# Building the one-hot matrices of the SAGE layers on the Scalar engine, through absolute offsets in SBUF, in place of the Vector engine comparison against an iota held in PSUM

A Trainium2 kernel in raw Bass, reviewed for correctness before it was run.

## The reference

~~~python
import numpy as np
import jax
import jax.numpy as jnp
def _softmax(x, axis=-1):
    return jax.nn.softmax(x, axis=axis)
def _gelu(x):
    return jax.nn.gelu(x, approximate=True)
def _silu(x):
    return jax.nn.silu(x)
def _sigmoid(x):
    return jax.nn.sigmoid(x)
def _layernorm(x, axis=-1, eps=1e-05):
    m = jnp.mean(x, axis=axis, keepdims=True)
    v = jnp.var(x, axis=axis, keepdims=True)
    return (x - m) / jnp.sqrt(v + eps)
def _scatter_add(tgt, idx, src, axis=0):
    return tgt.at[idx].add(src)
def _segment_sum(src, seg, n):
    return jax.ops.segment_sum(src, seg, n)
kernel_name = 'mk_gnn_resnorm_d2_gnn_r8_07e23e'
def setup_inputs(seed: int=0):
    np.random.seed(seed)
    _w = jnp.asarray
    def _rec_inputs():
        import jax
        import jax.numpy as jnp
        _gk = jax.random.key(seed)
        x = -0.000202 + 1 * jax.random.normal(jax.random.fold_in(_gk, 1), (6250, 128), jnp.float32)
        src = jax.random.randint(jax.random.fold_in(_gk, 2), (100000,), 0, 6250, jnp.int32)
        dst = jnp.minimum((6250 * jax.random.uniform(jax.random.fold_in(_gk, 3), (100000,)) ** 2.0).astype(jnp.int32), 49999)
        _o = jnp.argsort(dst, stable=True)
        src = src[_o]
        dst = dst[_o]
        edge_attr_16 = 0.00028786 + 0.999816 * jax.random.normal(jax.random.fold_in(_gk, 11), (100000, 16), jnp.float32)
        return (x, src, dst, edge_attr_16)
    x, src, dst, edge_attr_16 = _rec_inputs()
    def _L0_gnn_setup():
        import jax, jax.numpy as jnp
        import numpy as np
        N_NODES = 6250
        N_EDGES = 100000
        HIDDEN = 128
        N_LAYERS = 3
        def _sage_layer(x, src, dst, Wl_i, bl_i, Wr_i):
            msg = x[src]
            agg = jax.ops.segment_sum(msg, dst, num_segments=N_NODES)
            cnt = jax.ops.segment_sum(jnp.ones((src.shape[0],), x.dtype), dst, num_segments=N_NODES)
            mean = agg / jnp.clip(cnt, 1.0)[:, None]
            return mean @ Wl_i + bl_i + x @ Wr_i
        key = jax.random.key(seed)
        ks = jax.random.split(key, 6)
        x = jax.random.normal(ks[0], (N_NODES, HIDDEN), dtype=jnp.float32)
        edge_index = jax.random.randint(ks[1], (2, N_EDGES), 0, N_NODES, dtype=jnp.int64)
        scale = 1.0 / np.sqrt(HIDDEN)
        Wl = jax.random.normal(ks[2], (N_LAYERS, HIDDEN, HIDDEN), dtype=jnp.float32) * scale
        bl = jax.random.normal(ks[3], (N_LAYERS, HIDDEN), dtype=jnp.float32) * scale
        Wr = jax.random.normal(ks[4], (N_LAYERS, HIDDEN, HIDDEN), dtype=jnp.float32) * scale
        return {'x': x, 'edge_index': edge_index, 'Wl': Wl, 'bl': bl, 'Wr': Wr}
    _L0_gnn_all = _L0_gnn_setup()
    _L0_gnn_in = {k: v for k, v in _L0_gnn_all.items() if k in ('Wl', 'bl', 'Wr')}
    del _L0_gnn_all
    def _L1_gnn_setup():
        import jax, jax.numpy as jnp
        import numpy as np
        N, F, ED, E = (2500, 128, 16, 75000)
        EPS = 1e-05
        key = jax.random.key(seed)
        ks = jax.random.split(key, 8)
        x = jax.random.normal(ks[0], (N, F), dtype=jnp.float32)
        edge_index = jax.random.randint(ks[1], (2, E), 0, N, dtype=jnp.int64)
        edge_attr = jax.random.normal(ks[2], (E, ED), dtype=jnp.float32)
        zdim = 2 * F + ED
        sc = 1.0 / np.sqrt(zdim)
        Wf = jax.random.uniform(ks[3], (F, zdim), jnp.float32, -sc, sc)
        bf = jax.random.uniform(ks[4], (F,), jnp.float32, -sc, sc)
        Ws = jax.random.uniform(ks[5], (F, zdim), jnp.float32, -sc, sc)
        bs = jax.random.uniform(ks[6], (F,), jnp.float32, -sc, sc)
        bn_gamma = jnp.ones((F,), jnp.float32)
        bn_beta = jnp.zeros((F,), jnp.float32)
        ln_gamma = jnp.ones((F,), jnp.float32)
        ln_beta = jnp.zeros((F,), jnp.float32)
        return {'x': x, 'edge_index': edge_index, 'edge_attr': edge_attr, 'Wf': Wf, 'bf': bf, 'Ws': Ws, 'bs': bs, 'bn_gamma': bn_gamma, 'bn_beta': bn_beta, 'ln_gamma': ln_gamma, 'ln_beta': ln_beta}
    _L1_gnn_all = _L1_gnn_setup()
    _L1_gnn_in = {k: v for k, v in _L1_gnn_all.items() if k in ('Wf', 'bf', 'Ws', 'bs', 'bn_gamma', 'bn_beta', 'ln_gamma', 'ln_beta')}
    del _L1_gnn_all
    return {'x': x, 'src': src, 'dst': dst, 'edge_attr_16': edge_attr_16, 'L0_gnn_Wl': _L0_gnn_in['Wl'], 'L0_gnn_bl': _L0_gnn_in['bl'], 'L0_gnn_Wr': _L0_gnn_in['Wr'], 'L1_gnn_Wf': _L1_gnn_in['Wf'], 'L1_gnn_bf': _L1_gnn_in['bf'], 'L1_gnn_Ws': _L1_gnn_in['Ws'], 'L1_gnn_bs': _L1_gnn_in['bs'], 'L1_gnn_bn_gamma': _L1_gnn_in['bn_gamma'], 'L1_gnn_bn_beta': _L1_gnn_in['bn_beta'], 'L1_gnn_ln_gamma': _L1_gnn_in['ln_gamma'], 'L1_gnn_ln_beta': _L1_gnn_in['ln_beta']}
def reference(x, src, dst, edge_attr_16, L0_gnn_Wl, L0_gnn_bl, L0_gnn_Wr, L1_gnn_Wf, L1_gnn_bf, L1_gnn_Ws, L1_gnn_bs, L1_gnn_bn_gamma, L1_gnn_bn_beta, L1_gnn_ln_gamma, L1_gnn_ln_beta):
    import jax
    import jax.numpy as jnp
    def _L0_gnn_ref(x, edge_index, Wl, bl, Wr):
        import jax, jax.numpy as jnp
        import numpy as np
        N_NODES = 6250
        N_EDGES = 100000
        HIDDEN = 128
        N_LAYERS = 3
        def _sage_layer(x, src, dst, Wl_i, bl_i, Wr_i):
            msg = x[src]
            agg = jax.ops.segment_sum(msg, dst, num_segments=N_NODES)
            cnt = jax.ops.segment_sum(jnp.ones((src.shape[0],), x.dtype), dst, num_segments=N_NODES)
            mean = agg / jnp.clip(cnt, 1.0)[:, None]
            return mean @ Wl_i + bl_i + x @ Wr_i
        src, dst = (edge_index[0], edge_index[1])
        h = x
        for i in range(N_LAYERS):
            h = _sage_layer(h, src, dst, Wl[i], bl[i], Wr[i])
            if i < N_LAYERS - 1:
                h = jax.nn.relu(h)
        return h
    def _L1_gnn_ref(x, edge_index, edge_attr, Wf, bf, Ws, bs, bn_gamma, bn_beta, ln_gamma, ln_beta):
        import jax, jax.numpy as jnp
        import numpy as np
        N, F, ED, E = (2500, 128, 16, 75000)
        EPS = 1e-05
        n = x.shape[0]
        src, dst = (edge_index[0], edge_index[1])
        z = jnp.concatenate([x[dst], x[src], edge_attr], axis=-1)
        msg = jax.nn.sigmoid(z @ Wf.T + bf) * jax.nn.softplus(z @ Ws.T + bs)
        agg = jax.ops.segment_sum(msg, dst, num_segments=n)
        mu_b = agg.mean(axis=0)
        var_b = agg.var(axis=0)
        agg = (agg - mu_b) * jax.lax.rsqrt(var_b + EPS) * bn_gamma + bn_beta
        h = agg + x
        mu = h.mean(axis=-1, keepdims=True)
        var = h.var(axis=-1, keepdims=True)
        h = (h - mu) * jax.lax.rsqrt(var + EPS) * ln_gamma + ln_beta
        h = jax.nn.relu(h)
        return h + x
    edge_index = jnp.stack([src, dst])
    x = _layernorm(x + _L0_gnn_ref(x, edge_index, L0_gnn_Wl, L0_gnn_bl, L0_gnn_Wr), axis=-1)
    x = _layernorm(x + _L1_gnn_ref(x, edge_index, edge_attr_16, L1_gnn_Wf, L1_gnn_bf, L1_gnn_Ws, L1_gnn_bs, L1_gnn_bn_gamma, L1_gnn_bn_beta, L1_gnn_ln_gamma, L1_gnn_ln_beta), axis=-1)
    return x
_drawn_inputs = setup_inputs
def setup_inputs(seed=0):
    import zlib
    import numpy as np
    out = dict(_drawn_inputs(seed))
    spreads = {'L1_gnn_bn_gamma': (1.0, 0.535),
     'L1_gnn_bn_beta': (0.0, 0.275),
     'L1_gnn_ln_gamma': (1.0, 0.2),
     'L1_gnn_ln_beta': (0.0, 0.318)}
    factors = {'edge_attr_16': 8.0, 'L1_gnn_bf': 64.0, 'L1_gnn_bs': 64.0}
    for name, (base, spread) in spreads.items():
        noise = np.random.default_rng([zlib.crc32(name.encode()), seed]).standard_normal(out[name].shape)
        drawn = base * np.exp(spread * noise) if base else spread * noise
        out[name] = jnp.asarray(drawn.astype(out[name].dtype))
    for name, factor in factors.items():
        out[name] = (out[name] * factor).astype(out[name].dtype)
    return out
~~~

## The kernel before

This version passed the check below.

Parts that the change does not touch are left out, as marked.

~~~python
import concourse.bass as bass
from concourse import mybir
from concourse.alu_op_type import AluOpType as ALU
from contextlib import ExitStack
P = 128
N = 6250
E = 100000
F = 128
ED = 16
NW = -(-N // P)
NP = NW * P
NT = -(-E // P)
EP = NT * P
G = 4
UB = 16
GB = UB // G
NS = -(-(NT + NW - 1) // UB) * UB
NG = NS // G
NC = -(-NS // P)
CW = 7
NCH = NW // CW
FA = F + 1
SU = 32
SG = 8
SQ = SU // SG
NSG = NS // SG
SW = SG + 1
EA_TURNS = 23
EA_C = EP * ED // P // EA_TURNS
EA_GROUPS = [(0, 0), (0, 1), (0, 2), (1, 0), (1, 1), (1, 2), (2, 0), (2, 1)]
PAD = 1 << 20
EPS = 1e-5
assert EP * ED == P * EA_TURNS * EA_C and EA_TURNS + 1 < NS // SU and NS % SU == 0
assert NW == CW * NCH and EP == P * NT
def build_gnn(nc, x, xT, src, dst, ea, eaT, w0, bl, blT, w1, we, b1, bn, out):
    f32, i32, bf16 = mybir.dt.float32, mybir.dt.int32, mybir.dt.bfloat16
    ACT = mybir.ActivationFunctionType
    X = mybir.AxisListType.X
    ctx = ExitStack()
    with ctx:
        def sb(name, shape, dt=f32):
            return ctx.enter_context(nc.sbuf_tensor(name, shape, dt))
        def sem(name):
            return ctx.enter_context(nc.semaphore(name))
        def dram(name, shape, dt=f32):
            return nc.dram_tensor(name, shape, dt).ap()
# ... lines 47 to 62 left out
        res = pq[:, r_off:2 * r_off]
        dlo = sb("dlo", [P, NC * P])
        srcs = sb("srcs", [P, NC * P], i32)
        regs = sb("regs", [1, 4 * NC * P + NSG], i32)
        xT_sb = acc[:, 0:NW * F]
        zero = sb("zero", [P, 1])
        iota = sb("iota", [P, P])
        ident = sb("ident", [P, P])
        ones = sb("ones", [P, P])
        mask = sb("mask", [P, P])
        w0_sb = sb("w0_sb", [P, 3, 2 * F])
        w1_sb = sb("w1_sb", [P, 4 * F])
        we_sb = sb("we_sb", [ED, 2 * F])
        we_part = sb("we_part", [ED, 3, 2 * F], bf16)
        we_rows = sb("we_rows", [P, 2 * F], bf16)
        blT_sb = sb("blT_sb", [P, 3])
        bl2 = sb("bl2", [P, F])
        b1_sb = sb("b1_sb", [P, 2 * F])
        bn_sb = sb("bn_sb", [P, 4, F])
        inv = sb("inv", [P, NW])
        cnt = sb("cnt", [P, NW])
        gath = sb("gath", [P, SU * FA])
        msg = gath[:, :].rearrange("p (u f) -> p u f", f=FA)
        qg = gath[:, 0:UB * 2 * F].rearrange("p (g t f) -> p g t f", t=G, f=2 * F)
        idx = sb("idx", [P, SU], i32)
        work = sb("work", [P, 9728])
        hr = work[:, 0:896].rearrange("p (u f) -> p u f", f=F)
        hT = work[:, 896:1792].rearrange("p (u f) -> p u f", f=F)
        Y_STAGE, Q_STAGE = 1792, 1792
        oh8 = work[:, 6272:6272 + 2 * SG * P].rearrange("p (h u f) -> p h u f", h=2, f=P)
        tmp = work[:, 3584:4480].rearrange("p (u f) -> p u f", f=F)
        tmp2 = work[:, 4480:5376].rearrange("p (u f) -> p u f", f=F)
        x1c = work[:, 5376:6272].rearrange("p (u f) -> p u f", f=F)
        oh = work[:, 0:2048].rearrange("p (g t f) -> p g t f", g=GB, t=G)
        ohT = work[:, 2048:3072].rearrange("p (g t f) -> p g t f", g=2, t=G)
        pre = work[:, 3072:5120].rearrange("p (g t f) -> p g t f", g=2, t=G)
        lg = work[:, 5120:7168].rearrange("p (g t f) -> p g t f", g=2, t=G)
        sg = work[:, 7168:7680].rearrange("p (t f) -> p t f", t=G)
        sp_ = work[:, 7680:8192].rearrange("p (t f) -> p t f", t=G)
        mm = work[:, 8192:9216].rearrange("p (g t f) -> p g t f", g=2, t=G)
        ea_sb = sb("ea_sb", [P, UB, P], bf16)
        mean = sb("mean", [P, F])
        bscale = sb("bscale", [P, F])
        small = sb("small", [P, 4, F])
        st6 = sb("st6", [P, CW, 6])
        mv = sb("mv", [P, CW, 2])
        ve = sb("ve", [P, CW])
        rs = sb("rs", [P, CW])
        rt = sb("rt", [P, CW])
# ... lines 112 to 125 left out
        junk = part(NT)
        d_win = work[:, 5376:5376 + NT // 2].bitcast(bf16)
        d_rows = part(NC * P, i32)
        s_rows = part(NC * P, i32)
# ... lines 130 to 135 left out
        NB = NW + 1
# ... lines 137 to 140 left out
        tabf = sb("tabf", [P, 5, NC])
        tabi = sb("tabi", [P, 5, NC], i32)
        kcol8 = sb("kcol8", [P, NC])
        kint = sb("kint", [P, NC], i32)
        zero16 = sb("zero16", [1, 3 * FA], bf16)
        flag = sb("flag", [P, 1], i32)
        tri = sb("tri", [P, P])
        fd = sb("fd", [P, 1], i32)
        fs = sb("fs", [P, 1], i32)
        fe = sb("fe", [P, ED])
        fhi = sb("fhi", [P, 1], i32)
        fpos = sb("fpos", [P, 1], i32)
        fcol = sb("fcol", [P, 4])
        f_oh = sb("f_oh", [P, 52])
        f_tmp = sb("f_tmp", [P, 52])
        f_base = sb("f_base", [P, 52])
        ps = ctx.enter_context(nc.psum_tensor("ps", [P, 8, 512], f32))
        ps_flat = ps[:, :, :].rearrange("p b f -> p (b f)")
        iota_ps = ps[:, 7, 3 * P:4 * P]
        def ps_sums(h):
            return ps[:, 3 * h:3 * h + 3, 0:3 * FA]
        ps_prod = ps[:, 0:4, :].rearrange("p b (h f) -> p (b h) f", h=2)
        ps_tr = ps[:, 4:8, :].rearrange("p b (h f) -> p (b h) f", h=4)
        ps_pre = ps[:, 0:4, :].rearrange("p (g b) (h f) -> p g (b h) f", g=2, h=2)
        ps_ohT = ps[:, 4:6, :].rearrange("p g (t f) -> p g t f", t=G)
        ps_agg = ps[:, 6:8, :].rearrange("p g (t f) -> p g t f", t=G)
        names = """const loads dnat w0_in xT_first xT_rest y_written products dve cnt S
            tki tab tab_back idx_given idx_sorted ea_sorted rows rowsf rows_tr dlo_ready srcs_ready
            fl f_onehot f_rank f_pos f_scattered f_done
            idx_ready onehots added_groups summed_groups iota_put h_ready h_transposed h_copied
            prod_act prod_dve var_z rs_z coef_z x1_ready x1_tr x1_copied x1_prod p_done q_staged q_written x_kept acc_clear
            ea_in ea_1 ea_r1 ea_2 ea_r2 ea_3 ea_written ea_free we_split we_in
            qi oh1 oh_tr oh_copied pre_ready added absd expd logd diffd sigd spd msgd agg
            agg_added bn_sum bn_sq sq_ready sq_used cen_ready bv_var bv_rs
            passed y_free q_free o_free f_free h_scaled var_a rs_a coef_a normed_a a_used var_b rs_b coef_b o_ready o_written ones_col"""
        s = {n: sem("s_" + n) for n in names.split()}
        s_msg = [sem(f"s_msg{u}") for u in range(SU)]
        s_qg = [sem(f"s_qg{g}") for g in range(GB)]
        s_ea = [sem(f"s_ea{g}") for g in range(GB)]
        LOADS = 8
        FROM_ONE = ("products", "prod_act", "prod_dve", "h_copied", "x1_copied", "x1_prod", "h_transposed", "x1_tr", "x_kept", "o_ready", "ea_free", "spd", "msgd", "diffd", "y_free", "o_free", "f_free")
        block = ctx.enter_context(nc.Block())
        def alone(engine):
            engine.sem_inc(s["passed"], 1)
        PAIRS = [(0, 1), (2, 3), (4, 5), (6,)]
        QUADS = [(0, 1, 2, 3), (4, 5, 6)]
        XT_PARTS = [(0, 2), (2, NCH)]
        P_BANKS = (0, 1, 6, 7)
        def y_staged(slot, w=0, n=CW):
            return work[:, bass.ds(slot * (CW * F) + (Y_STAGE + w * F), n * F)].rearrange("p (u f) -> p u f", f=F)
        def q_staged(slot, w=0, n=CW):
            return work[:, bass.ds(slot * (CW * 2 * F) + (Q_STAGE + w * 2 * F), n * 2 * F)]\
                .rearrange("p (u f) -> p u f", f=2 * F)
        def chunk(t, it, n):
            return t[:, bass.ds(it * (CW * n), CW * n)].rearrange("p (u f) -> p u f", f=n)
        @block.sync
        def _(sp):
            for name, slots in (("summed_groups", SQ), ("added_groups", 2), ("p_done", 4), ("q_free", 2), ("q_staged", 2), ("pre_ready", GB),
                                ("added", GB), ("oh_copied", 2), ("agg", GB), ("agg_added", 2 * G)):
                sp.sem_inc(s[name], slots)
# ... lines 201 to 314 left out
        def _(pool):
            gp = nc.gpsimd
            gp.memset(ones[:, :], 1.0).then_inc(s["const"], 1)
            gp.memset(ident[:, :], 0.0).then_inc(s["const"], 1)
            gp.memset(tri[:, :], 1.0).then_inc(s["const"], 1)
            gp.memset(mask[:, :], 1.0).then_inc(s["const"], 1)
            gp.memset(msg[:, :, F:FA], 1.0).then_inc(s["ones_col"], 1)
            gp.iota(iota[:, :], pattern=[[1, P]], base=0, channel_multiplier=0,
                    allow_small_or_imprecise_dtypes=True).then_inc(s["const"], 1)
            gp.iota(kcol[:, :], pattern=[[P, NC]], base=0, channel_multiplier=1,
                    allow_small_or_imprecise_dtypes=True).then_inc(s["const"], 1)
            pool.wait_ge(s["const"], 6)
            gp.affine_select(out=ident[:, :], in_=ident[:, :], compare_op=ALU.not_equal, fill=1.0, base=0,
# ... lines 328 to 334 left out
            with pool.If(unsorted > 0):
                with pool.Fori(0, NT) as t:
                    pool.wait_ge(s["f_pos"], t + 1)
                    alone(pool)
                    off = bass.IndirectOffsetOnAxis(ap=fpos[:, 0:1], axis=0)
                    pool.indirect_dma_start(fb_dst, off, fd[:, :], None).then_inc(s["f_scattered"], 16)
                    pool.indirect_dma_start(fb_src, off, fs[:, :], None).then_inc(s["f_scattered"], 16)
                    pool.indirect_dma_start(fb_ea, off, fe[:, :], None).then_inc(s["f_scattered"], 16)
                    pool.wait_ge(s["f_scattered"], (t + 1) * 48)
                    pool.sem_inc(s["f_free"], 1)
                pool.wait_ge(s["idx_sorted"], 32)
            pool.wait_ge(s["idx_given"], 32)
            for c in range(NC):
                off = bass.IndirectOffsetOnAxis(ap=tki[:, c:c + 1], axis=0)
                pool.indirect_dma_start(d_rows[:, c * P:(c + 1) * P], None, dst_sorted, off).then_inc(s["rows"], 16)
                pool.indirect_dma_start(s_rows[:, c * P:(c + 1) * P], None, src_sorted, off).then_inc(s["rows"], 16)
            def sage_gathers(layer):
                pool.wait_ge(s["y_written"], (layer + 1) * (NCH * 16))
                alone(pool)
                with pool.Fori(0, NS // SU) as it:
                    for q in range(SQ):
                        pool.wait_ge(s["idx_ready"], layer * NSG + it * SQ + q + 1)
                        alone(pool)
                        for u in range(q * SG, (q + 1) * SG):
                            pool.indirect_dma_start(
                                msg[:, u, 0:F], None, y_dram,
                                bass.IndirectOffsetOnAxis(ap=idx[:, u:u + 1], axis=0)).then_inc(s_msg[u], 16)
            with pool.Fori(0, 2) as layer:
                sage_gathers(layer)
# ... lines 364 to 379 left out
            with pool.Fori(0, NCH) as it:
                hc, xc = chunk(cen, it, F), chunk(x_sb, it, F)
                gp.tensor_tensor(hc, hc, bscale[:, :].unsqueeze(1).to_broadcast([P, CW, F]), ALU.mult)\
                    .then_inc(s["h_scaled"], 1)
                pool.wait_ge(s["h_scaled"], it * 4 + 1)
                alone(pool)
                gp.tensor_tensor(hc, hc, bn_sb[:, 1, :].unsqueeze(1).to_broadcast([P, CW, F]), ALU.add)\
                    .then_inc(s["h_scaled"], 1)
                pool.wait_ge(s["h_scaled"], it * 4 + 2)
                alone(pool)
                gp.tensor_tensor(hc, hc, xc, ALU.add).then_inc(s["h_scaled"], 1)
                pool.wait_ge(s["h_scaled"], it * 4 + 3)
                alone(pool)
                gp.tensor_tensor(xc, xc, xc, ALU.add).then_inc(s["h_scaled"], 1)
        @block.tensor
        def _(pe):
            te = nc.tensor
            pe.wait_ge(s["w0_in"], 16)
            for it in range(NCH):
# ... lines 399 to 401 left out
                for b, wins in enumerate(PAIRS):
                    for u in wins:
                        w = it * CW + u
                        last = te.matmul(ps_prod[:, u, :], lhsT=xT_sb[:, w * P:(w + 1) * P], rhs=w0_sb[:, 0, :],
                                         start=True, stop=True)
                    last.then_inc(s["products"], 1)
                if it == NCH // 2:
                    pe.wait_ge(s["const"], 9)
                    pe.wait_ge(s["cnt"], 1)
                    te.matmul(ps[:, 6, 0:NB + 1], lhsT=ones[:, :], rhs=sch[:, 0, 0:NB + 1], start=True, stop=True)\
                        .then_inc(s["S"], 1)
            pe.wait_ge(s["loads"], LOADS * 16)
            pe.wait_ge(s["tki"], 1)
            unsorted = pe.value_load(flag[0:1, 0:1], min_val=0, max_val=P)
            with pe.If(unsorted > 0):
                with pe.Fori(0, NT) as t:
                    pe.wait_ge(s["f_onehot"], t + 1)
                    te.matmul(ps[:, 6, 0:NB], lhsT=tri[:, :], rhs=f_oh[:, 0:NB], start=True, stop=True)
                    te.matmul(ps[:, 7, 0:NB], lhsT=ones[:, :], rhs=f_oh[:, 0:NB], start=True, stop=True)\
                        .then_inc(s["f_rank"], 1)
            pe.wait_ge(s["rowsf"], 1)
            te.matmul(iota_ps, lhsT=ident[:, :], rhs=iota[:, :], start=True, stop=True).then_inc(s["iota_put"], 1)
            for c in range(2 * NC):
                rows, slot = (d_rowsf, c) if c < NC else (s_rowsf, c - NC + 8)
                last = te.transpose(ps_tr[:, slot, :], rows[:, c % NC * P:(c % NC + 1) * P], ident[:, :])
            last.then_inc(s["rows_tr"], 1)
            pe.wait_ge(s["ones_col"], 1)
            pe.wait_ge(s["tab_back"], 112)
            g_regs = [pe.alloc_register(f"pe_s{u}") for u in range(SG)]
            def sage_sums(layer):
                pe.wait_ge(s["prod_act"], (layer + 1) * (NCH * 2) + 1)
                pe.wait_ge(s["prod_dve"], (layer + 1) * (NCH * 2) + 1)
                alone(pe)
                with pe.Fori(0, NS // SU) as it:
                    for q in range(SQ):
                        group = layer * NSG + it * SQ + q
                        pe.reg_load(g_regs, regs[0:1, bass.ds(it * SU + (q * SG + 3 * NC * P), SG)])
                        places = [pe.snap(r, min_val=0, max_val=2 * 512 + 2 * FA) for r in g_regs]
                        pe.wait_ge(s["added_groups"], group + 1)
                        for b in range(3):
                            te.matmul(ps[:, 3 * (q % 2) + b, 0:3 * FA], lhsT=zero16[:, 0:P], rhs=zero16[:, :],
                                      start=True, stop=False)
                        pe.wait_ge(s["onehots"], group + 1)
                        for i in range(SG):
                            u = q * SG + i
                            pe.wait_ge(s_msg[u], layer * (NS // SU * 16) + (it + 1) * 16)
                            last = te.matmul(ps_flat[:, bass.ds(places[i] + q % 2 * (3 * 512), FA)],
                                             lhsT=oh8[:, q % 2, i, :], rhs=msg[:, u, :], start=False, stop=False)
                        for b in range(3):
                            last = te.matmul(ps[:, 3 * (q % 2) + b, 0:1], lhsT=zero16[:, 0:P], rhs=zero16[:, 0:1],
                                             start=False, stop=True)
                        last.then_inc(s["summed_groups"], 1)
            def sage_layer(layer):
                sage_sums(layer)
                pe.wait_ge(s["added_groups"], (layer + 1) * NSG + 2)
                alone(pe)
                with pe.Fori(0, NCH) as it:
                    c = layer * NCH + it
                    for k, wins in enumerate(QUADS):
                        pe.wait_ge(s["h_ready"], c * CW + wins[-1] + 1)
                        pe.wait_ge(s["h_copied"], c * 2 + 1)
                        for u in wins:
                            last = te.transpose(ps_tr[:, u, :], hr[:, u, :], ident[:, :])
                        last.then_inc(s["h_transposed"], 1)
                    for b, wins in enumerate(PAIRS):
                        pe.wait_ge(s["h_copied"], c * 2 + b // 2 + 1 + 1)
                        pe.wait_ge(s["prod_dve"] if b % 2 else s["prod_act"], (c + NCH) * 2 + 1)
                        for u in wins:
# ... lines 470 to 475 left out
            sage_sums(2)
            pe.wait_ge(s["added_groups"], 3 * NSG + 2)
            with pe.Fori(0, NCH) as it:
                pe.wait_ge(s["x1_ready"], it + 1)
# ... lines 480 to 539 left out
            for j in range(NG, NG + GB):
                conv_step(j, j % GB, NG // GB, wins, 0)
            pe.wait_ge(s["agg_added"], NS + 8)
            a3 = acc[:, :].rearrange("p (w f) -> p w f", f=FA)
            for w in range(0, NW, 4):
                n = min(4, NW - w)
                last = te.matmul(ps[:, 0, 0:n * F], lhsT=ones[:, :], rhs=a3[:, w:w + n, 0:F],
                                 start=w == 0, stop=w + n == NW)
            last.then_inc(s["bn_sum"], 1)
            for i, w in enumerate(range(0, NW, 4)):
                n = min(4, NW - w)
                pe.wait_ge(s["sq_ready"], i + 1)
                te.matmul(ps[:, 1, 0:n * F], lhsT=mask[:, :] if w + n == NW else ones[:, :],
                          rhs=work[:, 5376 + i % 2 * 512:5376 + i % 2 * 512 + n * F],
                          start=w == 0, stop=w + n == NW).then_inc(s["sq_used"], 1)
        @block.scalar
        def _(act):
            sc = nc.scalar
            act.dma_start(bl2[:, :], every_partition(bl[2, :], F)).then_inc(s["loads"], 16)
            act.dma_start(b1_sb[:, :], every_partition(b1, 2 * F)).then_inc(s["loads"], 16)
# ... lines 560 to 568 left out
            def first_products(it):
                act.wait_ge(s["products"], (it + 1) * 4 + 1)
                sc.copy(y_staged(it % 2), ps_prod[:, 0:CW, 0:F]).then_inc(s["prod_act"], 2)
                sc.copy(chunk(res, it, F), ps_prod[:, 0:CW, F:2 * F]).then_inc(s["prod_dve"], 2)
            first_products(0)
            with act.Fori(1, NCH) as it:
                act.wait_ge(s["y_free"], it)
                first_products(it)
            act.wait_ge(s["rows_tr"], 1)
            act.wait_ge(s["loads"], LOADS * 16)
            sc.copy(dlo[:, :], ps_tr[:, 0:NC, :].rearrange("p c e -> p (c e)")).then_inc(s["dlo_ready"], 1)
            act.wait_ge(s["srcs_ready"], 1)
            def ea_first_part(n):
                act.wait_ge(s["ea_in"], (n + 1) * 16)
                act.wait_ge(s["ea_free"], n + 1)
                alone(act)
                sc.copy(ea_part[0], ea_chunk(n)).then_inc(s["ea_1"], 1)
            def ea_next_part(n, k):
                act.wait_ge(s[f"ea_r{k}"], n + 1)
                alone(act)
                sc.copy(ea_part[k], ea_chunk(n)).then_inc(s[f"ea_{k + 1}"], 1)
            def sage_indices(layer, a=0, b=NS // SU, first_part=False, other_parts=False):
                with act.Fori(a, b) as it:
                    for q in range(SQ):
                        act.wait_ge(s["summed_groups"], layer * NSG + it * SQ + q + 1)
                        sc.copy(idx[:, q * SG:(q + 1) * SG], srcs[:, bass.ds(it * SU + q * SG, SG)])\
                            .then_inc(s["idx_ready"], 1)
                        if other_parts and q % 2:
                            ea_next_part(it - 1, q // 2 + 1)
                    if first_part:
                        ea_first_part(it)
            with act.Fori(0, 2) as layer:
                sage_indices(layer)
                with act.Fori(0, NCH) as it:
                    c = layer * NCH + it
                    act.wait_ge(s["products"], (c + NCH) * 4 + 1)
                    for k, wins in enumerate(QUADS):
                        act.wait_ge(s["h_transposed"], c * 2 + k + 1 + 1)
                        alone(act)
                        sc.activation(hT[:, wins[0]:wins[-1] + 1, :], ps_tr[:, wins[0]:wins[-1] + 1, :], ACT.Relu,
                                      bias=blT_sb[:, bass.ds(layer, 1)]).then_inc(s["h_copied"], 1)
                    act.wait_ge(s["y_free"], c + NCH)
                    for b in (0, 2):
                        act.wait_ge(s["products"], (c + NCH) * 4 + b + 1 + 1)
                        w, n = PAIRS[b][0], len(PAIRS[b])
                        sc.copy(y_staged(it % 2, w, n), ps_prod[:, w:w + n, 0:F])
                        sc.copy(res[:, bass.ds(it * (CW * F) + w * F, n * F)].rearrange("p (u f) -> p u f", f=F),
                                ps_prod[:, w:w + n, F:2 * F]).then_inc(s["prod_act"], 1)
            sage_indices(2, 0, 1, first_part=True)
            sage_indices(2, 1, EA_TURNS, first_part=True, other_parts=True)
            sage_indices(2, EA_TURNS, EA_TURNS + 1, other_parts=True)
            sage_indices(2, EA_TURNS + 1)
            act.preload_act_table_set("natural_log_exp_and_others")
            def inverse_deviation(k, n, ve_, rs_, used):
                act.wait_ge(s["var_" + k], n + 1)
                if not isinstance(n, int) or n > 0:
                    act.wait_ge(s[used[0]], n + used[1])
                sc.activation(rs_[:, :], ve_[:, :], ACT.Ln).then_inc(s["rs_" + k], 1)
                act.wait_ge(s["rs_" + k], n * 2 + 1)
                sc.activation(rs_[:, :], rs_[:, :], ACT.Exp, scale=-0.5).then_inc(s["rs_" + k], 1)
            def apply_norm(out_, in_, rs_, nm_):
                for u in range(CW):
                    last = sc.activation(out_[:, u, :], in_[:, u, :], ACT.Identity, bias=nm_[:, u:u + 1],
                                         scale=rs_[:, u:u + 1])
                return last
            def norm_x1(it):
                inverse_deviation("z", it, ve, rs, ("x1_ready", 0))
                act.wait_ge(s["coef_z"], it + 1)
                act.wait_ge(s["x_kept"], it + 1)
                act.wait_ge(s["x1_tr"], it * 2 + 1)
                apply_norm(x1c, hr, rs, nm).then_inc(s["x1_ready"], 1)
            def copy_q(it, last):
                act.wait_ge(s["x1_prod"], it * 4 + 1)
                for k, wins in enumerate(QUADS):
                    act.wait_ge(s["x1_tr"], it * 2 + k + 1 + 1)
                    sc.copy(hT[:, wins[0]:wins[-1] + 1, :], ps_tr[:, wins[0]:wins[-1] + 1, :]).then_inc(s["x1_copied"], 1)
                act.wait_ge(s["q_free"], it + 1)
                for b, wins in enumerate(PAIRS):
                    n = len(wins)
                    if b == 2 and not last:
                        norm_x1(it + 1)
                    act.wait_ge(s["x1_prod"], it * 4 + b + 1 + 1)
                    sc.copy(q_staged(it % 2, wins[0], n),
                            ps[:, 2 + b % 2, 0:n * 2 * F].rearrange("p (u f) -> p u f", f=2 * F)).then_inc(s["q_staged"], 1)
            norm_x1(0)
            with act.Fori(0, NCH - 1) as it:
                copy_q(it, False)
            copy_q(NCH - 1, True)
            def ok(g):
                return not isinstance(g, int) or 0 <= g < NG
            def indices(g, slot):
                act.wait_ge(s["added"], g + 1)
                sc.copy(idx[:, slot * G:(slot + 1) * G], srcs[:, bass.ds(g * G, G)]).then_inc(s["qi"], 1)
            def conv_step(j, slot):
                g = j - 2
                if ok(g):
# ... lines 665 to 667 left out
                    log_ = lg[:, slot % 2, :, :]
                    sc.activation(log_, pre[:, slot % 2, :, :], ACT.Abs).then_inc(s["absd"], 1)
                if ok(j - 3):
                    act.wait_ge(s["diffd"], j - 3 + 2)
                    sc.activation(sg, sg, ACT.Exp).then_inc(s["sigd"], 1)
                if ok(g):
                    act.wait_ge(s["absd"], g + 1)
                    sc.activation(log_, log_, ACT.Exp, scale=-1.0).then_inc(s["expd"], 1)
                    act.wait_ge(s["expd"], g + 1)
                    sc.activation(log_, log_, ACT.Ln, bias=1.0).then_inc(s["logd"], 1)
                if ok(j + 2) and ok(j):
                    indices(j + 2, (slot + 2) % GB)
                if ok(j):
                    act.wait_ge(s["oh_tr"], j + 1)
                    act.wait_ge(s["pre_ready"], j + 3)
                    sc.copy(ohT[:, slot % 2, :, :], ps_ohT[:, slot % 2, :, :]).then_inc(s["oh_copied"], 1)
            act.wait_ge(s["q_written"], NCH * 16)
            act.wait_ge(s["x_kept"], NCH + 1)
# ... lines 686 to 701 left out
            act.wait_ge(s["bv_var"], 1)
            sc.activation(small[:, 1, :], small[:, 0, :], ACT.Ln).then_inc(s["bv_rs"], 1)
            act.wait_ge(s["bv_rs"], 1)
            sc.activation(small[:, 1, :], small[:, 1, :], ACT.Exp, scale=-0.5).then_inc(s["bv_rs"], 1)
            def last_norms(a, b):
                if a is not None:
# ... lines 708 to 727 left out
        def _(dve):
# ... lines 729 to 806 left out
            with dve.If(unsorted > 0):
                with dve.Fori(0, NT) as t:
# ... lines 809 to 815 left out
                    dve.wait_ge(f0, t * 6 + 3)
                    v.tensor_scalar(f_oh[:, 0:NB], iota[:, 0:NB], fcol[:, 1:2], None, ALU.is_equal)\
                        .then_inc(s["f_onehot"], 1)
                    dve.wait_ge(s["f_rank"], t + 1)
                    v.tensor_tensor(f_tmp[:, 0:NB], ps[:, 6, 0:NB], f_base[:, 0:NB], ALU.add).then_inc(f0, 1)
                    dve.wait_ge(f0, t * 6 + 4)
                    v.tensor_tensor_reduce(out=row(JK), in0=f_tmp[:, 0:NB], in1=f_oh[:, 0:NB], scale=1.0, scalar=0.0,
                                           op0=ALU.mult, op1=ALU.add, accum_out=fcol[:, 2:3]).then_inc(f0, 1)
                    v.tensor_tensor(f_base[:, 0:NB], ps[:, 7, 0:NB], f_base[:, 0:NB], ALU.add).then_inc(f0, 1)
                    dve.wait_ge(f0, t * 6 + 6)
                    v.tensor_copy(fpos[:, :], fcol[:, 2:3]).then_inc(s["f_pos"], 1)
            dve.wait_ge(s["products"], NCH * 4 + 1)
            v.memset(acc[:, :], 0.0).then_inc(s["acc_clear"], 1)
            dve.wait_ge(s["rows"], 2 * NC * 16)
            for c in range(NC):
                v.tensor_scalar(d_rowsf[:, c * P:(c + 1) * P], d_rows[:, c * P:(c + 1) * P],
                                sch[:, W128, c:c + 1], None, ALU.subtract)
            v.tensor_copy(s_rowsf, s_rows).then_inc(s["rowsf"], 1)
            dve.wait_ge(s["rows_tr"], 1)
            v.tensor_copy(srcs[:, :], ps_tr[:, 8:8 + NC, :].rearrange("p c e -> p (c e)")).then_inc(s["srcs_ready"], 1)
            dve.wait_ge(s["dlo_ready"], 1)
            dve.wait_ge(s["tab_back"], 112)
            dve.wait_ge(s["iota_put"], 1)
            dve.wait_ge(s["acc_clear"], 1)
            dve.wait_ge(s["loads"], LOADS * 16)
            w_regs = [dve.alloc_register(f"dve_w{u}") for u in range(UB)]
            a3 = acc[:, :].rearrange("p (w f) -> p w f", f=FA)
            def load_windows(first):
                dve.reg_load(w_regs, regs[0:1, bass.ds(first, UB)])
                return [dve.snap(r, min_val=0, max_val=(NW - 1) * FA) for r in w_regs]
            b_regs = [dve.alloc_register(f"dve_b{q}") for q in range(SQ)]
            def ea_rest(n, k):
                dve.wait_ge(s[f"ea_{k}"], n + 1)
                alone(dve)
                v.tensor_tensor(ea_chunk(n), ea_chunk(n), ea_part[k - 1], ALU.subtract).then_inc(s[f"ea_r{k}"], 1)
            def sage_onehots(layer, k, q):
                dve.wait_ge(s["summed_groups"], layer * NSG + k + 3)
                v.tensor_tensor(oh8[:, q % 2, :, :], iota_ps.unsqueeze(1).to_broadcast([P, SG, P]),
                                dlo[:, bass.ds(k * SG, SG)].unsqueeze(2).to_broadcast([P, SG, P]),
                                ALU.is_equal).then_inc(s["onehots"], 1)
            def sage_turn(layer, it, last, split=False):
                dve.reg_load(b_regs, regs[0:1, bass.ds(it * SQ + 4 * NC * P, SQ)])
                bases = [dve.snap(r, min_val=0, max_val=(NW - SW) * FA) for r in b_regs]
                for q in range(SQ):
                    if not (last and q == SQ - 1):
                        sage_onehots(layer, it * SQ + q + 1, q + 1)
                    group = layer * NSG + it * SQ + q
                    dve.wait_ge(s["summed_groups"], group + SQ + 1)
                    dve.wait_ge(s["added_groups"], group + 2)
                    a = acc[:, bass.ds(bases[q], SW * FA)].rearrange("p (b f) -> p b f", b=3)
                    v.tensor_tensor(a, a, ps_sums(q % 2), ALU.add).then_inc(s["added_groups"], 1)
                    if split and q % 2:
                        ea_rest(it, q // 2 + 1)
            def sage_adds(layer, split=0):
                sage_onehots(layer, 0, 0)
                if split:
                    with dve.Fori(0, split) as it:
                        sage_turn(layer, it, False, True)
                with dve.Fori(split, NS // SU - 1) as it:
                    sage_turn(layer, it, False)
                sage_turn(layer, NS // SU - 1, True)
            def inverse_counts(layer):
                dve.wait_ge(s["added_groups"], (layer + 1) * NSG + 2)
                link(v.tensor_scalar(cnt[:, :], a3[:, :, F], 1.0, None, ALU.max))
                link(v.reciprocal(inv[:, :], cnt[:, :]))
                alone(dve)
            n_links = chain[0]
            with dve.Fori(0, 2) as layer:
                in_loop(layer, 2, n_links)
                sage_adds(layer)
                inverse_counts(layer)
                dve.wait_ge(s["prod_act"], (layer + 1) * (NCH * 2) + 1)
                dve.wait_ge(s["prod_dve"], (layer + 1) * (NCH * 2) + 1)
                alone(dve)
                def new_h(it):
                    c = layer * NCH + it
                    dve.wait_ge(s["h_transposed"], c * 2 + 1)
                    for u in range(CW):
                        w = it * CW + u
                        v.scalar_tensor_tensor(
                            out=hr[:, u, :], in0=acc[:, bass.ds(w * FA, F)], scalar=inv[:, bass.ds(w, 1)],
                            in1=res[:, bass.ds(w * F, F)], op0=ALU.mult, op1=ALU.add).then_inc(s["h_ready"], 1)
                    dve.wait_ge(s["h_ready"], (c + 1) * CW)
                    v.tensor_copy(acc[:, bass.ds(it * (CW * FA), CW * FA)], zero[:, :].to_broadcast([P, CW * FA]))\
                        .then_inc(s["acc_clear"], 1)
                def copy_products(it):
# ... lines 902 to 917 left out
            link(v.tensor_tensor(x_sb[:, :].rearrange("p (u f) -> p u f", f=F),
                                 x_sb[:, :].rearrange("p (u f) -> p u f", f=F),
                                 bl2[:, :].unsqueeze(1).to_broadcast([P, NW, F]), ALU.add))
            for k in range(3):
                last = v.tensor_copy(we_part[:, k, :], we_sb[:, :])
# ... lines 923 to 970 left out
            def add_b1(it):
                for b, wins in enumerate(PAIRS):
                    n = len(wins)
                    dve.wait_ge(s["x1_prod"], it * 4 + b + 1 + 1)
                    v.tensor_tensor(
                        pq[:, bass.ds(it * (CW * 2 * F) + wins[0] * 2 * F, n * 2 * F)].rearrange("p (u f) -> p u f", u=n),
                        ps[:, P_BANKS[b], 0:n * 2 * F].rearrange("p (u f) -> p u f", u=n),
                        b1_sb[:, :].unsqueeze(1).to_broadcast([P, n, 2 * F]), ALU.add).then_inc(s["p_done"], 1)
            dve.wait_ge(s["ea_free"], EA_TURNS + 1)
            new_x1(0)
            new_x1(1)
# ... lines 982 to 1047 left out
            for w in range(0, NW, 4):
                n = min(4, NW - w)
                v.tensor_tensor(cen[:, w * F:(w + n) * F].rearrange("p (u f) -> p u f", f=F), a3[:, w:w + n, 0:F],
                                mean[:, :].unsqueeze(1).to_broadcast([P, n, F]), ALU.subtract).then_inc(s["cen_ready"], 1)
            NQ = -(-NW // 4)
            dve.wait_ge(s["sq_used"], NQ)
# ... lines 1054 to 1089 left out
_INS = ["x", "xT", "src", "dst", "ea", "eaT", "w0", "bl", "blT", "w1", "we", "b1", "bn"]
def kernel(**inputs):
# ... lines 1092 to 1114 left out
    for name in _INS:
        v = np.ascontiguousarray(arrays[name])
        ins[f"in_{name}"] = v
        args.append(nc.dram_tensor(f"in_{name}", v.shape, mybir.dt.from_np(v.dtype), kind="ExternalInput").ap())
    out = nc.dram_tensor("out", (N, F), mybir.dt.from_np(np.dtype(f)), kind="ExternalOutput").ap()
# ... lines 1120 to 1123 left out
~~~

## The change

The Vector engine both built the one-hot matrices for the segment sums and added the sums into `acc`, so this version moves the one-hots to the Scalar engine. For each slot ACT computes `off = |dlo - iota|` with an Abs activation that takes `dlo` as its per-partition bias. One Relu over eight slots, `relu(1 - off)`, then gives the exact 0/1 matrix in `oh8`. The source indices are issued two groups ahead from the same loop, and the iota copy in PSUM with its semaphore goes away.

~~~diff
--- before.py
+++ after.py
@@ -89,8 +89,9 @@
         hr = work[:, 0:896].rearrange("p (u f) -> p u f", f=F)
         hT = work[:, 896:1792].rearrange("p (u f) -> p u f", f=F)
         Y_STAGE, Q_STAGE = 1792, 1792
         oh8 = work[:, 6272:6272 + 2 * SG * P].rearrange("p (h u f) -> p h u f", h=2, f=P)
+        off = work[:, 6272 + 2 * SG * P:6272 + 3 * SG * P].rearrange("p (u f) -> p u f", f=P)
         tmp = work[:, 3584:4480].rearrange("p (u f) -> p u f", f=F)
         tmp2 = work[:, 4480:5376].rearrange("p (u f) -> p u f", f=F)
         x1c = work[:, 5376:6272].rearrange("p (u f) -> p u f", f=F)
         oh = work[:, 0:2048].rearrange("p (g t f) -> p g t f", g=GB, t=G)
@@ -155,9 +156,8 @@
         f_tmp = sb("f_tmp", [P, 52])
         f_base = sb("f_base", [P, 52])
         ps = ctx.enter_context(nc.psum_tensor("ps", [P, 8, 512], f32))
         ps_flat = ps[:, :, :].rearrange("p b f -> p (b f)")
-        iota_ps = ps[:, 7, 3 * P:4 * P]
         def ps_sums(h):
             return ps[:, 3 * h:3 * h + 3, 0:3 * FA]
         ps_prod = ps[:, 0:4, :].rearrange("p b (h f) -> p (b h) f", h=2)
         ps_tr = ps[:, 4:8, :].rearrange("p b (h f) -> p (b h) f", h=4)
@@ -166,9 +166,9 @@
         ps_agg = ps[:, 6:8, :].rearrange("p g (t f) -> p g t f", t=G)
         names = """const loads dnat w0_in xT_first xT_rest y_written products dve cnt S
             tki tab tab_back idx_given idx_sorted ea_sorted rows rowsf rows_tr dlo_ready srcs_ready
             fl f_onehot f_rank f_pos f_scattered f_done
-            idx_ready onehots added_groups summed_groups iota_put h_ready h_transposed h_copied
+            idx_ready onehots added_groups summed_groups offsets h_ready h_transposed h_copied
             prod_act prod_dve var_z rs_z coef_z x1_ready x1_tr x1_copied x1_prod p_done q_staged q_written x_kept acc_clear
             ea_in ea_1 ea_r1 ea_2 ea_r2 ea_3 ea_written ea_free we_split we_in
             qi oh1 oh_tr oh_copied pre_ready added absd expd logd diffd sigd spd msgd agg
             agg_added bn_sum bn_sq sq_ready sq_used cen_ready bv_var bv_rs
@@ -419,9 +419,8 @@
                     te.matmul(ps[:, 6, 0:NB], lhsT=tri[:, :], rhs=f_oh[:, 0:NB], start=True, stop=True)
                     te.matmul(ps[:, 7, 0:NB], lhsT=ones[:, :], rhs=f_oh[:, 0:NB], start=True, stop=True)\
                         .then_inc(s["f_rank"], 1)
             pe.wait_ge(s["rowsf"], 1)
-            te.matmul(iota_ps, lhsT=ident[:, :], rhs=iota[:, :], start=True, stop=True).then_inc(s["iota_put"], 1)
             for c in range(2 * NC):
                 rows, slot = (d_rowsf, c) if c < NC else (s_rowsf, c - NC + 8)
                 last = te.transpose(ps_tr[:, slot, :], rows[:, c % NC * P:(c % NC + 1) * P], ident[:, :])
             last.then_inc(s["rows_tr"], 1)
@@ -586,20 +585,35 @@
             def ea_next_part(n, k):
                 act.wait_ge(s[f"ea_r{k}"], n + 1)
                 alone(act)
                 sc.copy(ea_part[k], ea_chunk(n)).then_inc(s[f"ea_{k + 1}"], 1)
-            def sage_indices(layer, a=0, b=NS // SU, first_part=False, other_parts=False):
-                with act.Fori(a, b) as it:
-                    for q in range(SQ):
-                        act.wait_ge(s["summed_groups"], layer * NSG + it * SQ + q + 1)
-                        sc.copy(idx[:, q * SG:(q + 1) * SG], srcs[:, bass.ds(it * SU + q * SG, SG)])\
-                            .then_inc(s["idx_ready"], 1)
-                        if other_parts and q % 2:
-                            ea_next_part(it - 1, q // 2 + 1)
-                    if first_part:
-                        ea_first_part(it)
+            def sage_indices(layer, g, q):
+                sc.copy(idx[:, q * SG:(q + 1) * SG], srcs[:, bass.ds(g * SG, SG)]).then_inc(s["idx_ready"], 1)
+            def sage_onehots(layer, it, last, first_part=False, other_parts=False):
+                for q in range(SQ):
+                    g = it * SQ + q
+                    act.wait_ge(s["summed_groups"], layer * NSG + g + 3)
+                    alone(act)
+                    if not (last and q >= 2):
+                        sage_indices(layer, g + 2, (q + 2) % SQ)
+                    for i in range(SG):
+                        sc.activation(off[:, i, :], iota[:, :], ACT.Abs, scale=-1.0,
+                                      bias=dlo[:, bass.ds(g * SG + i, 1)]).then_inc(s["offsets"], 1)
+                    act.wait_ge(s["offsets"], (layer * NSG + g + 1) * SG)
+                    sc.activation(oh8[:, q % 2, :, :], off, ACT.Relu, scale=-1.0, bias=1.0).then_inc(s["onehots"], 1)
+                    if other_parts and q % 2:
+                        ea_next_part(it - 1, q // 2 + 1)
+                if first_part:
+                    ea_first_part(it)
+            def sage_starts(layer):
+                act.wait_ge(s["summed_groups"], layer * NSG + SQ)
+                for q in range(2):
+                    sage_indices(layer, q, q)
             with act.Fori(0, 2) as layer:
-                sage_indices(layer)
+                sage_starts(layer)
+                with act.Fori(0, NS // SU - 1) as it:
+                    sage_onehots(layer, it, False)
+                sage_onehots(layer, NS // SU - 1, True)
                 with act.Fori(0, NCH) as it:
                     c = layer * NCH + it
                     act.wait_ge(s["products"], (c + NCH) * 4 + 1)
                     for k, wins in enumerate(QUADS):
@@ -613,12 +627,16 @@
                         w, n = PAIRS[b][0], len(PAIRS[b])
                         sc.copy(y_staged(it % 2, w, n), ps_prod[:, w:w + n, 0:F])
                         sc.copy(res[:, bass.ds(it * (CW * F) + w * F, n * F)].rearrange("p (u f) -> p u f", f=F),
                                 ps_prod[:, w:w + n, F:2 * F]).then_inc(s["prod_act"], 1)
-            sage_indices(2, 0, 1, first_part=True)
-            sage_indices(2, 1, EA_TURNS, first_part=True, other_parts=True)
-            sage_indices(2, EA_TURNS, EA_TURNS + 1, other_parts=True)
-            sage_indices(2, EA_TURNS + 1)
+            sage_starts(2)
+            sage_onehots(2, 0, False, first_part=True)
+            with act.Fori(1, EA_TURNS) as it:
+                sage_onehots(2, it, False, first_part=True, other_parts=True)
+            sage_onehots(2, EA_TURNS, False, other_parts=True)
+            with act.Fori(EA_TURNS + 1, NS // SU - 1) as it:
+                sage_onehots(2, it, False)
+            sage_onehots(2, NS // SU - 1, True)
             act.preload_act_table_set("natural_log_exp_and_others")
             def inverse_deviation(k, n, ve_, rs_, used):
                 act.wait_ge(s["var_" + k], n + 1)
                 if not isinstance(n, int) or n > 0:
@@ -834,9 +852,8 @@
             dve.wait_ge(s["rows_tr"], 1)
             v.tensor_copy(srcs[:, :], ps_tr[:, 8:8 + NC, :].rearrange("p c e -> p (c e)")).then_inc(s["srcs_ready"], 1)
             dve.wait_ge(s["dlo_ready"], 1)
             dve.wait_ge(s["tab_back"], 112)
-            dve.wait_ge(s["iota_put"], 1)
             dve.wait_ge(s["acc_clear"], 1)
             dve.wait_ge(s["loads"], LOADS * 16)
             w_regs = [dve.alloc_register(f"dve_w{u}") for u in range(UB)]
             a3 = acc[:, :].rearrange("p (w f) -> p w f", f=FA)
@@ -847,34 +864,25 @@
             def ea_rest(n, k):
                 dve.wait_ge(s[f"ea_{k}"], n + 1)
                 alone(dve)
                 v.tensor_tensor(ea_chunk(n), ea_chunk(n), ea_part[k - 1], ALU.subtract).then_inc(s[f"ea_r{k}"], 1)
-            def sage_onehots(layer, k, q):
-                dve.wait_ge(s["summed_groups"], layer * NSG + k + 3)
-                v.tensor_tensor(oh8[:, q % 2, :, :], iota_ps.unsqueeze(1).to_broadcast([P, SG, P]),
-                                dlo[:, bass.ds(k * SG, SG)].unsqueeze(2).to_broadcast([P, SG, P]),
-                                ALU.is_equal).then_inc(s["onehots"], 1)
-            def sage_turn(layer, it, last, split=False):
+            def sage_turn(layer, it, split=False):
                 dve.reg_load(b_regs, regs[0:1, bass.ds(it * SQ + 4 * NC * P, SQ)])
                 bases = [dve.snap(r, min_val=0, max_val=(NW - SW) * FA) for r in b_regs]
                 for q in range(SQ):
-                    if not (last and q == SQ - 1):
-                        sage_onehots(layer, it * SQ + q + 1, q + 1)
                     group = layer * NSG + it * SQ + q
                     dve.wait_ge(s["summed_groups"], group + SQ + 1)
                     dve.wait_ge(s["added_groups"], group + 2)
                     a = acc[:, bass.ds(bases[q], SW * FA)].rearrange("p (b f) -> p b f", b=3)
                     v.tensor_tensor(a, a, ps_sums(q % 2), ALU.add).then_inc(s["added_groups"], 1)
                     if split and q % 2:
                         ea_rest(it, q // 2 + 1)
             def sage_adds(layer, split=0):
-                sage_onehots(layer, 0, 0)
                 if split:
                     with dve.Fori(0, split) as it:
-                        sage_turn(layer, it, False, True)
-                with dve.Fori(split, NS // SU - 1) as it:
-                    sage_turn(layer, it, False)
-                sage_turn(layer, NS // SU - 1, True)
+                        sage_turn(layer, it, True)
+                with dve.Fori(split, NS // SU) as it:
+                    sage_turn(layer, it)
             def inverse_counts(layer):
                 dve.wait_ge(s["added_groups"], (layer + 1) * NSG + 2)
                 link(v.tensor_scalar(cnt[:, :], a3[:, :, F], 1.0, None, ALU.max))
                 link(v.reciprocal(inv[:, :], cnt[:, :]))
~~~

## The check

The check is the build for the chip, then a run in the instruction-level simulator with its race detector on. The run must end, and the outputs must be finite and agree with the reference within bounds. The ways it can end:

A. it passes
B. a data race: two accesses to the same memory (SBUF, PSUM or DRAM) that nothing orders, a PSUM bank conflict among them
C. a semaphore race: a wait that different increments can meet, or an increment or clear that is not ordered with a wait and can change what the wait sees
D. deadlock or hang: instructions wait on each other for ever, whether the build finds the cycle, the simulator stops, or the run times out
E. NaN or inf turns up in an output or on the way
F. wrong values: finite, but they differ from the reference by more than the check allows
G. a read of memory that was never written or still holds another tile's data, or an access out of bounds
H. the build refuses the kernel: no space, an operand or instruction that the hardware rules do not allow, or a check of the builder such as low-precision accumulation
I. the chip stops the program with an error

## The review, before the run

Constants: NW=49, NS=832, SG=8, SQ=4, NSG=104, 26 turns per layer, EA_TURNS=23.

**Index pipeline: safe.** Group k=g+2 is issued after `summed_groups >= layer*NSG + g + 3`, which is k+1, the old bound. With the initial 4, groups up to k-4 are summed, so idx slot `(q + 2) % SQ` and its `msg` columns are free. Increments per layer are 2 from `sage_starts` plus 102, which makes 104.

**oh8: safe between engines.** Group g writes half `q % 2` after group g-2 is summed. PE waits `onehots >= group+1`, with one increment per group.

**Semaphore counts: safe.** `offsets` rises by 8 per group, and the wait `(layer*NSG + g + 1) * SG` matches, up to 2496.

**Deadlock: none found.**
- ACT at group 4n+3 needs sums through 4n+1.
- Those need adds through 4n-1, which DVE does before `ea_rest(n-1, 2)`.
- `ea_first_part(n)` then frees `ea_rest(n, 1)`.
- The layer-2 turns 0, 1–22, 23, 24 and 25 are each covered once.

**Numerics: safe.** `dlo` and `iota` are integers exact in fp32. The result is 1 on equality and 0 elsewhere, the PAD value included.

**Space and PSUM.** `off` is work[8320:9344] of 9728. The conv phase's `mm` overlaps it, but only much later and behind ACT's own signals. The hidden ea buffers seem to lie in `pq`, which `add_b1` writes after the wait for `ea_free`. PSUM traffic only shrinks. `iota` reaches ACT through PE's `const` wait and `rows_tr`.

**ACT against itself: not closed.** An engine's next instruction can start before the last one's result has landed, so the file guards dependencies inside one engine with semaphores.
- Read-after-write: Ln to Exp waits on `rs_`, and the conv phase's Exp to Ln waits on `expd`.
- Write-after-read: `inverse_deviation` waits on ACT's own `x1_ready` before rewriting `rs`. DVE waits on its own `h_ready` before clearing `acc`. Pool waits on `h_scaled` before doubling `xc`.

The new code guards only the Abs-to-Relu step, with `offsets`. Two others are left.

1. `dlo` is written by ACT itself: `sc.copy(dlo[:, :], ...).then_inc(s["dlo_ready"], 1)`. The old reader was DVE, behind `dve.wait_ge(s["dlo_ready"], 1)`. Now ACT reads it as `bias=dlo[:, bass.ds(g * SG + i, 1)]` and never waits for `dlo_ready`.
   - `srcs_ready` does not imply it, because DVE increments that after `rows_tr` only, before its own `dlo_ready` wait.
   - For groups 0 and 1 of layer 0 the `summed_groups` waits ask for 3 and 4, and SP's initial 4 meets them at once.
   - So nothing orders the copy before the first Abs.

2. `off` has one buffer. The Relu of group g reads all of it, and the Abs of group g+1 writes `off[:, 0, :]`.
   - Between them stands only `summed_groups >= g+4`, which says PE finished group g-1.
   - PE's sum of group g-1 does not depend on that Relu.
   - ACT never waits for `onehots >= g+1`. The reuse is therefore unordered at every group.

The VectorE page of the Trainium skill reports stale same-engine reads with no semaphore between producer and consumer, including a ScalarE accumulator output used as the next op's scale. It also says one intervening op removed them, and three copies stand between the `dlo` copy and the first Abs. A real chip might therefore survive, but a detector that follows semaphores would see no order.

Least trust: ACT's unguarded reuse of `off` and its unguarded read of `dlo`. A wait on `dlo_ready` once, and on the previous group's `onehots` before the first Abs, would close both. The kernel passes only if the detector takes one engine's program order as enough, and the existing self-waits argue against that.

Chances: A 0.18, B 0.70, C 0.02, D 0.03, E 0.01, F 0.02, G 0.01, H 0.03, I 0.00

Forecast: B

## The result

The version failed with a data race.

~~~text
RaceCondition: Single-core race (core 0)
READ(dlo) without proper synchronization with prior op WRITE(dlo) which is Activation instruction #23, but this READ is only synchronized with Activation instructions through #20.
Prior Instruction I-2585 : ACT TensorCopy wait:S[s_loads]>=128 out=[dt.float32@dlo_set:[[896, 128], [1, 896]]] in=[dt.float32@ps_set+2048:[[4096, 128], [1, 896]]]  update:S[s_dlo_ready]++1
Current Instruction I-2627 : ACT Activation out=[dt.float32@work_set+8320:[[9728, 128], [1, 128]]] in=[dt.float32@iota_set:[[128, 128], [1, 128]], dt.float32@dlo_set:R[Activation_tmp_2625][[896, 128], [1, 1]], -1, 0] func=ActivationFunctionType.Abs  update:S[s_offsets]++1
~~~

## The repair

A later version passed the same check. Against the failing version:

~~~diff
--- before.py
+++ after.py
@@ -84,19 +84,18 @@
         gath = sb("gath", [P, SU * FA])
         msg = gath[:, :].rearrange("p (u f) -> p u f", f=FA)
         qg = gath[:, 0:UB * 2 * F].rearrange("p (g t f) -> p g t f", t=G, f=2 * F)
         idx = sb("idx", [P, SU], i32)
         work = sb("work", [P, 9728])
         hr = work[:, 0:896].rearrange("p (u f) -> p u f", f=F)
         hT = work[:, 896:1792].rearrange("p (u f) -> p u f", f=F)
         Y_STAGE, Q_STAGE = 1792, 1792
         oh8 = work[:, 6272:6272 + 2 * SG * P].rearrange("p (h u f) -> p h u f", h=2, f=P)
-        off = work[:, 6272 + 2 * SG * P:6272 + 3 * SG * P].rearrange("p (u f) -> p u f", f=P)
         tmp = work[:, 3584:4480].rearrange("p (u f) -> p u f", f=F)
         tmp2 = work[:, 4480:5376].rearrange("p (u f) -> p u f", f=F)
         x1c = work[:, 5376:6272].rearrange("p (u f) -> p u f", f=F)
         oh = work[:, 0:2048].rearrange("p (g t f) -> p g t f", g=GB, t=G)
         ohT = work[:, 2048:3072].rearrange("p (g t f) -> p g t f", g=2, t=G)
         pre = work[:, 3072:5120].rearrange("p (g t f) -> p g t f", g=2, t=G)
         lg = work[:, 5120:7168].rearrange("p (g t f) -> p g t f", g=2, t=G)
         sg = work[:, 7168:7680].rearrange("p (t f) -> p t f", t=G)
         sp_ = work[:, 7680:8192].rearrange("p (t f) -> p t f", t=G)
@@ -570,18 +569,20 @@
                 sc.copy(y_staged(it % 2), ps_prod[:, 0:CW, 0:F]).then_inc(s["prod_act"], 2)
                 sc.copy(chunk(res, it, F), ps_prod[:, 0:CW, F:2 * F]).then_inc(s["prod_dve"], 2)
             first_products(0)
             with act.Fori(1, NCH) as it:
                 act.wait_ge(s["y_free"], it)
                 first_products(it)
             act.wait_ge(s["rows_tr"], 1)
             act.wait_ge(s["loads"], LOADS * 16)
             sc.copy(dlo[:, :], ps_tr[:, 0:NC, :].rearrange("p c e -> p (c e)")).then_inc(s["dlo_ready"], 1)
+            act.wait_ge(s["dlo_ready"], 1)
+            act.wait_ge(s["const"], 9)
             act.wait_ge(s["srcs_ready"], 1)
             def ea_first_part(n):
                 act.wait_ge(s["ea_in"], (n + 1) * 16)
                 act.wait_ge(s["ea_free"], n + 1)
                 alone(act)
                 sc.copy(ea_part[0], ea_chunk(n)).then_inc(s["ea_1"], 1)
             def ea_next_part(n, k):
                 act.wait_ge(s[f"ea_r{k}"], n + 1)
                 alone(act)
@@ -590,22 +591,22 @@
                 sc.copy(idx[:, q * SG:(q + 1) * SG], srcs[:, bass.ds(g * SG, SG)]).then_inc(s["idx_ready"], 1)
             def sage_onehots(layer, it, last, first_part=False, other_parts=False):
                 for q in range(SQ):
                     g = it * SQ + q
                     act.wait_ge(s["summed_groups"], layer * NSG + g + 3)
                     alone(act)
                     if not (last and q >= 2):
                         sage_indices(layer, g + 2, (q + 2) % SQ)
                     for i in range(SG):
-                        sc.activation(off[:, i, :], iota[:, :], ACT.Abs, scale=-1.0,
+                        sc.activation(oh8[:, q % 2, i, :], iota[:, :], ACT.Abs, scale=-1.0,
                                       bias=dlo[:, bass.ds(g * SG + i, 1)]).then_inc(s["offsets"], 1)
                     act.wait_ge(s["offsets"], (layer * NSG + g + 1) * SG)
-                    sc.activation(oh8[:, q % 2, :, :], off, ACT.Relu, scale=-1.0, bias=1.0).then_inc(s["onehots"], 1)
+                    sc.activation(oh8[:, q % 2, :, :], oh8[:, q % 2, :, :], ACT.Relu, scale=-1.0, bias=1.0).then_inc(s["onehots"], 1)
                     if other_parts and q % 2:
                         ea_next_part(it - 1, q // 2 + 1)
                 if first_part:
                     ea_first_part(it)
             def sage_starts(layer):
                 act.wait_ge(s["summed_groups"], layer * NSG + SQ)
                 for q in range(2):
                     sage_indices(layer, q, q)
             with act.Fori(0, 2) as layer:
~~~

## Which parts matter

Each of these was run through the same check:

- only the part of the repair at lines 579 to 579 (from `act.wait_ge(s["srcs_ready"], 1)`) of the failing version: failed with a data race ("RaceCondition: Single-core race (core 0) / WRITE(work) without proper synchronization with prior op READ(work) which is Activation instruction #35, but this WRITE is only synchronized with Activation instructions through #34. / Prior Instruction I-2684 : ACT Activation wait:S[s_offsets]>=R[Activation_tmp_2681] out=[dt.float32@work_set+6272:[[9728, 128], [1, 1024]]] in=[dt.float32@work_set+8320:[[9728, 128], [1, 1024]], 1, -1, 0] func=ActivationFunctionType.Relu  update:S[s_onehots]++1")
- only the part of the repair at lines 599 to 602 (from `sc.activation(off[:, i, :], iota[:, :], ACT.Abs, scale=-1.0,`) of the failing version: failed with a data race, as before
- the repair without its part at lines 93 to 93 (from `off = work[:, 6272 + 2 * SG * P:6272 + 3 * SG * P].rearrange("p (u f) `) of the failing version: passed the check
- the repair without its part at lines 579 to 579 (from `act.wait_ge(s["srcs_ready"], 1)`) of the failing version: failed with a data race, as before

## Why

The change makes ACT a producer and consumer of its own data in two new places. Each has a pair of instructions with program order only and no semaphore between them.

**First report: `dlo`.** ACT writes it with `sc.copy(dlo[:, :], ps_tr[:, 0:NC, :].rearrange("p c e -> p (c e)")).then_inc(s["dlo_ready"], 1)`. Before the change the one-hots were built by DVE, behind `dve.wait_ge(s["dlo_ready"], 1)`. Now ACT reads it as `bias=dlo[:, bass.ds(g * SG + i, 1)]`, and ACT never waits on `dlo_ready`.

The waits it does pass do not help. `srcs_ready` comes from DVE after `rows_tr`, ahead of DVE's own `dlo_ready` wait. In group 0 of layer 0, `summed_groups` must reach 4 in `sage_starts` and 3 in `sage_onehots`. SP's initial 4 meets both. The first Abs is thus ordered only "through #20", while the copy is "#23". The printed code does not show which signal gives #20.

**Second race, hidden behind the first: `off`.** There is one buffer for all groups. Before group g+1, ACT waits for `summed_groups` of g+4 within the layer. That means the initial 4 plus groups 0 to g-1, and none of those sums needs the Relu of group g.

The run with only the added waits reports exactly this. From the copy as #23, compute instructions count as follows: two index copies (#24, #25), group 0's index copy (#26), eight Abs (#27 to #34) and the Relu (#35). The `offsets` wait orders ACT through #34. The reported unordered read is #35, the Relu reading `work_set+8320`. By this count the offending write is group 1's first Abs; the message as printed does not show the current instruction.

**What the repair does.** Both working parts are needed, and the runs show it:
- With only the waits at line 579, the `off` race remains.
- With only lines 599 to 602, or with the whole repair less line 579, it fails with a data race as before.

The line 579 part adds `act.wait_ge(s["dlo_ready"], 1)`, which orders the copy before the first Abs. It also adds `act.wait_ge(s["const"], 9)`. The two waits were not run apart. The report names `dlo`, which points to the first wait. `iota` already appears ordered through PE's `const` wait and `rows_tr`, so the `const` wait is probably redundant (not run).

Lines 599 to 602 write the Abs into `oh8[:, q % 2, i, :]` and apply the Relu in place. The half used by group g is rewritten by group g+2, after a wait for `summed_groups` of g+5. That covers the sum of group g. PE runs that sum only after `pe.wait_ge(s["onehots"], group + 1)`, which the Relu of group g raises. The reuse is now ordered by a round trip through PE. This is a real cure: the single unordered buffer is gone and every reuse has a semaphore path.

Removing the definition of `off` at line 93 is cleanup. The repair without it passed.

A smaller alternative for the second race would keep `off` and wait on the previous group's `onehots` before the first Abs (not run).

## On a chip

The evidence does not settle this. The VectorE page of the Trainium skill reports stale same-engine reads when no semaphore stands between producer and consumer, but says one intervening DVE op removed them, and three index copies on ACT stand between the `dlo` copy and the first Abs. For a write overtaking an earlier read, as with `off`, no page gives a measurement; an index copy usually lies between, but in the last turn of a layer the Abs of groups q=2 and q=3 follows the previous Relu directly.

## The review in hindsight

The review named both places and the right letter. The deciding step was to ask, of each value ACT now both writes and reads, which semaphore orders the pair, and to see that the `dlo_ready` wait had stayed with DVE. It also used the file's own self-waits, such as the one on `expd`, as evidence that program order would not be accepted. The runs confirm both findings, in the order in which the code reaches them.

One statement is too broad: "The reuse is therefore unordered at every group." After layer 0, `summed_groups` stands at 4 + 104 = 108, and `sage_starts(1)` waits for 104 + 4 = 108. That requires the last group's sum and hence its Relu, so the first group of layer 1 is ordered, and likewise that of layer 2. The other groups of layers 0 and 1 are as described. In layer 2 the `ea_free` wait in `ea_first_part` may order the first group of some turns as well; the code that raises `ea_free` is not printed.

The suggested cure for `off`, a wait on the previous group's `onehots`, was not run; the later version used the two halves of `oh8` instead.

## What to carry to other kernels

When work moves from one engine to another, list every value the new engine both produces and consumes: the wait that ordered it may have stayed with the old engine. In these runs the check did not take program order within ACT as ordering, for a read after a write (`dlo`) or for a write after a read (`off`). For each scratch buffer, take the wait before its reuse, subtract the initial count, and see whether the remaining increments depend on the last reader. After curing one race, look for the next: here the first report hid a second.
